# Two-layer graph attention network over 200,000 edges sorted by node

A Trainium2 kernel in raw Bass, and a series of changes to it. Each change is traced through the code, then its result is given.

The kernel works in phases, each with its own block and semaphores: projection and sorting, building of steps, edge scores, softmax numerators, aggregation, node update, a second attention, and a final normalisation. The edge phases run G = 416 groups of U = 4 steps; each step pairs up to 128 edges with one of 98 blocks of nodes. The GpSimd queue gathers neighbour rows by indirect DMA into RING = 6 slots, the scalar and vector engines build one-hot matrices, and the tensor engine multiplies them into two PSUM buffers chosen by `g % 2`. The vector engine reads those buffers and, in `aggregate` and `attend`, adds them into `node_tab`. Counting semaphores such as `picked`, `picked_used`, `summed` and `added` tell each engine when a buffer is full or free.

## The inputs

The reference program's inputs, by name, type and shape:

~~~text
x: float32 [12500, 256]
src: int32 [200000]
dst: int32 [200000]
edge_type_64: int32 [200000]
L0_gnn_query_emb: float32 [256]
L0_gnn_Wq: float32 [256, 256]
L0_gnn_bq: float32 [256]
L0_gnn_Wk: float32 [256, 256]
L0_gnn_bk: float32 [256]
L0_gnn_Wv: float32 [256, 256]
L0_gnn_bv: float32 [256]
L0_gnn_rel_w: float32 [64, 64]
L0_gnn_Wo: float32 [256, 256]
L0_gnn_bo: float32 [256]
L0_gnn_gamma: float32 [256]
L0_gnn_beta: float32 [256]
L1_gnn_W1: float32 [256, 256]
L1_gnn_b1: float32 [256]
L1_gnn_W2: float32 [256, 256]
L1_gnn_b2: float32 [256]
L1_gnn_wa1: float32 [256]
L1_gnn_ba1: float32 [1]
L1_gnn_wa2: float32 [256]
L1_gnn_ba2: float32 [1]
~~~

## The kernel

This version passes the check below. Parts that the changes do not touch are left out, as marked.

~~~python
import concourse.bass as bass
from concourse import mybir
from contextlib import ExitStack
fp32 = mybir.dt.float32
bf16 = mybir.dt.bfloat16
i32 = mybir.dt.int32
ALU = mybir.AluOpType
ACT = mybir.ActivationFunctionType
AX = mybir.AxisListType
P = 128
N = 12500
E = 200000
D = 256
H = 4
DH = D // H
R = 64
NB = -(-N // P)
LAST_ROWS = N - (NB - 1) * P
T = -(-E // P)
U = 4
V = 4
TURN = U * V
LAG = 2
RING = 6
G = -(-(T + NB - 1) // TURN) * V
QUARTER = G // 4
S = G * U
BANKS = -(-S // 512)
C = S // P
AW = D + H
XW = D + 4
LOGN = 18
F = (1 << LOGN) // P
NODE_BITS = 14
NODE_MASK = (1 << NODE_BITS) - 1
KEY_BIAS = 1 << 30
PAD_NODE = NB * P - 1
EPS = 1e-5
LOWEST = -1.0e30
# ... lines 40 to 84 left out
def early(b, n=2):
    return isinstance(b, int) and b < n
def skewed(eng, stages, step=None):
# ... lines 88 to 90 left out
    def turn(i, w):
        for lag, stage in stages:
            if not isinstance(i, int) or 0 <= i - lag < NB:
                stage(i - lag, (w - lag) % 4)
    for i in range(first):
        turn(i, i % 4)
# ... lines 97 to 107 left out
def blocks_of(nc, eng, places, g):
    at = (g % QUARTER) * U
    return nc.values_load_multi_w_load_instructions(
        places[g // QUARTER * 32:g // QUARTER * 32 + 1, at:at + U], engines=[eng.engine], min_val=0, max_val=NB - 1,
        skip_runtime_bounds_check_because="the merged order of tiles and blocks ends at the last block")[1]
def gnn_kernel(nc, x, src, dst, edge_type, query, wq, bq, wk, bk, wv, bv, rel_w, wo, bo, gamma, beta,
               w1, b1, w2, b2, wa1, ba1, wa2, ba2, out):
    with ExitStack() as ctx:
        def sb(name, shape, dt=fp32):
            return ctx.enter_context(nc.sbuf_tensor(name, shape, dt))
        def dram(name, shape, dt=fp32):
            return nc.dram_tensor(name, shape, dt, kind="Internal").ap()
        t = {}
        t["k_rows"] = dram("k_rows", (N, D))
        t["v_rows"] = dram("v_rows", (N, D))
        t["x1_rows"] = dram("x1_rows", (N, D))
        t["xj_rows"] = dram("xj_rows", (N, XW))
        t["sorted_keys"] = dram("sorted_keys", (1 << LOGN,), i32)
        t["node_tab"] = sb("node_tab", [P, NB * AW])
        t["ident"] = sb("ident", [P, P])
        t["ident_h"] = sb("ident_h", [P, P], bf16)
        t["iota"] = sb("iota", [P, P])
        t["ones"] = sb("ones", [P, P])
        t["ones_h"] = sb("ones_h", [P, P], bf16)
        for layer in range(2):
            t[f"other{layer}"] = sb(f"other{layer}", [P, S], i32)
            t[f"local{layer}"] = sb(f"local{layer}", [P, S])
            t[f"places{layer}"] = sb(f"places{layer}", [P, S // 4], i32)
        t["rel"] = sb("rel", [P, S])
        t["what"] = t["rel"][:, :].bitcast(bf16).rearrange("p (n s) -> p n s", n=2)
        t["score"] = sb("score", [P, S * H])
        t["a1_tab"] = sb("a1_tab", [P, NB])
        t["x"], t["src"], t["dst"], t["edge_type"], t["out"] = x, src, dst, edge_type, out
# ... lines 141 to 148 left out
def project_and_sort(nc, t, query, wq, bq, wk, bk, wv, bv):
    x, tab, ident, ones = t["x"], t["node_tab"], t["ident"], t["ones"]
    with ExitStack() as ctx:
        def sb(name, shape, dt=fp32):
            return ctx.enter_context(nc.sbuf_tensor(name, shape, dt))
        def sem(name):
            return ctx.enter_context(nc.semaphore(name))
# ... lines 156 to 169 left out
        ps_xt = ctx.enter_context(nc.psum_tensor("ps_xt", [P, 2, P], fp32))
        ps_q = ctx.enter_context(nc.psum_tensor("ps_q", [P, D], fp32))
        ps_kv = [ctx.enter_context(nc.psum_tensor(f"ps_kv{u}", [P, 2 * D], fp32)) for u in range(2)]
        ps_flip = ctx.enter_context(nc.psum_tensor("ps_flip", [P, 4, 512], fp32))
# ... lines 174 to 251 left out
        def _(act):
            act.wait_ge(weights_in, 7 * 16)
            nc.scalar.mul(q01[:, :], q_col[:, :], 0.1).then_inc(q01_ready, 1)
            act.wait_ge(q01_ready, 1)
            def enhance(b, u):
                act.wait_ge(xt_ready, b + 1)
                for c in range(2):
                    last = nc.scalar.activation(enh[u][:, c, :], ps_xt[:, c, :], ACT.Identity, bias=q01[:, c:c + 1])
                last.then_inc(enh_ready, 1)
            def evacuate(b, u):
                act.wait_ge(mm_done, b + 1)
                if not early(b):
                    act.wait_ge(kv_stored[u], (b - u) * 16)
                nc.scalar.activation(tab[:, bass.ds(b * AW, D)], ps_q[:, :], ACT.Copy, scale=float(DH) ** -0.5)\
                    .then_inc(q_left, 1)
                nc.scalar.activation(kv_out[u][:, :], ps_kv[u][:, :], ACT.Copy).then_inc(evacuated, 1)
            enhance(0, 0)
            def body(b, u):
                if not (isinstance(b, int) and b == NB - 1):
                    enhance(b + 1, 1 - u)
                evacuate(b, u)
            def copy_flipped(r):
                for bank in range(4):
                    act.wait_ge(flipped, 4 * r + bank + 1)
                    nc.scalar.activation(keys[0][:, bank * 512:(bank + 1) * 512].bitcast(fp32),
                                         ps_flip[:, bank, :], ACT.Copy).then_inc(flip_copied, 1)
            pairs_and_flips(act, body, copy_flipped)
# ... lines 279 to 283 left out
            def transpose(b, u):
                pe.wait_ge(x_loaded[u], (b - u) * 8 + 16)
                for c in range(2):
                    last = nc.tensor.transpose(ps_xt[:, c, :], x_in[u][:, c * P:(c + 1) * P], ident[:, :])
                last.then_inc(xt_ready, 1)
# ... lines 289 to 372 left out
def build_steps(nc, t):
    with ExitStack() as ctx:
        def sb(name, shape, dt=fp32):
            return ctx.enter_context(nc.sbuf_tensor(name, shape, dt))
        def sem(name):
            return ctx.enter_context(nc.semaphore(name))
# ... lines 379 to 391 left out
        ps_tile = ctx.enter_context(nc.psum_tensor("ps_tile", [P, BANKS * 4, P], fp32))
        ps_val = [ctx.enter_context(nc.psum_tensor(f"ps_val{k}", [P, 4, P], fp32)) for k in range(BANKS)]
# ... lines 394 to 405 left out
        def _(sp):
            sp.wait_ge(pads_set, 1)
            for n in names[0]:
                a = t[n]
                sp.dma_start(raw[n][:, 0:full_c, :], a[0:full_c * P * P].rearrange("(c q e) -> q c e", q=P, e=P)).then_inc(edges_in, 16)
                sp.dma_start(raw[n][0:full_q, full_c, :],
                             a[full_c * P * P:(full_c * P + full_q) * P].rearrange("(q e) -> q e", e=P)).then_inc(edges_in, 16)
                sp.dma_start(raw[n][full_q:full_q + 1, full_c, 0:rest],
                             a[E - rest:E].rearrange("(q e) -> q e", q=1)).then_inc(edges_in, 16)
            sp.dma_start(raw["key"][:, :, :], t["sorted_keys"][0:C * P * P].rearrange("(c q e) -> q c e", q=P, e=P))\
                .then_inc(edges_in, 16)
        @block.gpsimd
        def _(pool):
            step = Serial(pool, pool_step)
            for n, pad in zip(names[0], (PAD_NODE, 0, 0)):
                step(nc.gpsimd.memset(raw[n][:, full_c:C, :], pad))
            pool.sem_inc(pads_set, 1)
            step(nc.gpsimd.iota(iota_p[:, :], [[1, P]], base=P, channel_multiplier=0,
                                allow_small_or_imprecise_dtypes=True))
            step(nc.gpsimd.iota(partition[:, :], [[P, 2]], base=0, channel_multiplier=1,
                                allow_small_or_imprecise_dtypes=True))
            step(nc.gpsimd.memset(tile_end[:, 0, 0:1], -1.0))
            pool.sem_inc(ids_set, 1)
        @block.scalar
        def _(act):
            act.wait_ge(edges_in, (3 * 3 + 1) * 16)
            for a in arrays[0][1:]:
                nc.scalar.copy(a[:, :, :].bitcast(fp32), a[:, :, :]).then_inc(far_ready, 1)
            for n, (layer, v, chunks) in enumerate(fills):
                if v > 0:
                    into = t["what"][:, 1, :] if v == 2 else t[f"other{layer}"]
                    act.wait_ge(val_ready, n + 1)
                    nc.scalar.copy(into[:, chunks[0] * P:(chunks[-1] + 1) * P].rearrange("p (c s) -> p c s", s=P),
                                   ps_val[n % BANKS][:, 0:len(chunks), :]).then_inc(val_left[n % BANKS], 1)
        @block.vector
        def _(dve):
# ... lines 442 to 482 left out
            store_places(0)
            step(dve.tensor_scalar(t["what"][:, 0, :], t["local0"][:, :], -1.0, float(P), ALU.max, ALU.min))
            find_hits(1)
            store_places(1)
            find_places(1)
        @block.tensor
        def _(pe):
            for layer in range(2):
                pe.wait_ge(before_ready, layer + 1)
                if layer:
                    pe.wait_ge(tile_left, 1)
                for j in range(BANKS):
                    chunks = range(j * 4, min(C, j * 4 + 4))
                    for k in range(2):
                        last = nc.tensor.matmul(ps_tile[:, chunks[0]:chunks[-1] + 1, :], t["ones_h"][:, :],
                                                before[:, chunks[0]:chunks[-1] + 1, k, :], start=(k == 0), stop=(k == 1))
                last.then_inc(tile_ready, 1)
                pe.wait_ge(hit_ready, layer + 1)
                if layer == 0:
                    pe.wait_ge(far_ready, 2)
                for n, (l, v, chunks) in enumerate(fills):
                    if l == layer:
                        if n >= BANKS:
                            pe.wait_ge(val_left[n % BANKS], n // BANKS)
                        for c in chunks:
                            near = [c - 1, c] if c else [c]
                            for a in near:
                                last = nc.tensor.matmul(ps_val[n % BANKS][:, c - chunks[0], :], arrays[layer][v][:, a, :].bitcast(fp32),
                                                        hit[:, c, a - c + 1, :], start=(a == near[0]), stop=(a == c))
                        last.then_inc(val_ready, 1)
def edge_scores(nc, t, rel_w):
    with ExitStack() as ctx:
        def sb(name, shape, dt=fp32):
            return ctx.enter_context(nc.sbuf_tensor(name, shape, dt))
        def pb(name, shape, dt=fp32):
            return ctx.enter_context(nc.psum_tensor(name, shape, dt))
        def sem(name):
            return ctx.enter_context(nc.semaphore(name))
        rel_in = sb("rel_in", [R, DH])
        rel_02 = sb("rel_02", [R, DH])
        rows = [sb(f"s_rows{u}", [P, U, D]) for u in range(RING)]
        prod = sb("prod", [P, U, D])
        what = t["what"]
        minus_p = sb("minus_p", [P, 1])
        apart = [sb(f"apart{u}", [P, 2, U, P], bf16) for u in range(2)]
        hot = [sb(f"hot{u}", [P, 2, U, P]) for u in range(2)]
        ps_what = [pb(f"ps_what{u}", [P, 2, U, P], bf16) for u in range(2)]
        ps_q = [pb(f"ps_q{u}", [P, U, D]) for u in range(2)]
        ps_rel = [pb(f"ps_rel{u}", [P, U, DH]) for u in range(2)]
        weights_in, rel_ready = sem("rel_in_sem"), sem("rel_ready")
        rows_in, rows_used = [sem(f"s_rows_in{u}") for u in range(RING)], sem("s_rows_used")
        minus_ready, turned, apart_ready, hot_ready = (sem(f"s_{n}") for n in ("minus_ready", "turned", "apart_ready", "hot_ready"))
        picked, picked_used, scored = sem("s_picked"), sem("s_picked_used"), sem("s_scored")
        block = ctx.enter_context(nc.Block())
        @block.sync
        def _(sp):
            sp.dma_start(rel_in[:, :], rel_w).then_inc(weights_in, 16)
        @block.gpsimd
        def _(pool):
            nc.gpsimd.iota(minus_p[:, :], [[1, 1]], base=0, channel_multiplier=-1,
                           allow_small_or_imprecise_dtypes=True).then_inc(minus_ready, 1)
            for g in range(G):
                if g >= RING:
                    pool.wait_ge(rows_used, g - RING + 1)
                for k in range(U):
                    pool.indirect_dma_start(out=rows[g % RING][:, k, :], out_offset=None, in_=t["k_rows"],
                                            in_offset=bass.IndirectOffsetOnAxis(ap=t["other0"][:, g * U + k:g * U + k + 1], axis=0))\
                        .then_inc(rows_in[g % RING], 16)
        @block.scalar
        def _(act):
            act.wait_ge(weights_in, 16)
            nc.scalar.mul(rel_02[:, :], rel_in[:, :], 0.2).then_inc(rel_ready, 1)
            act.wait_ge(minus_ready, 1)
            for g in range(G):
                act.wait_ge(turned, g + 1)
                nc.scalar.activation(apart[g % 2][:, :, :, :], ps_what[g % 2][:, :, :, :], ACT.Abs,
                                     bias=minus_p[:, 0:1]).then_inc(apart_ready, 1)
                act.wait_ge(apart_ready, g + 1)
                if g >= 2:
                    act.wait_ge(picked, g - 1)
                nc.scalar.activation(hot[g % 2][:, :, :, :], apart[g % 2][:, :, :, :], ACT.Relu,
                                     scale=-1.0, bias=t["ones"][:, 0:1]).then_inc(hot_ready, 1)
        @block.vector
        def _(dve):
            for g in range(G):
                by_head = rows[g % RING][:, :, :].rearrange("p k (h d) -> p k h d", h=H)
                dve.wait_ge(picked, g + 1)
                dve.wait_ge(rows_in[g % RING], 16 * U * (g // RING + 1))
                if g:
                    dve.wait_ge(scored, g)
                dve.tensor_tensor(prod[:, :, :].rearrange("p k (h d) -> p k h d", h=H), by_head,
                                  ps_rel[g % 2][:, :, :].unsqueeze(2).broadcast_to([P, U, H, DH]), ALU.add).then_inc(rows_used, 1)
                dve.wait_ge(rows_used, g + 1)
                dve.tensor_tensor(prod[:, :, :], prod[:, :, :], ps_q[g % 2][:, :, :], ALU.mult).then_inc(picked_used, 1)
                dve.wait_ge(picked_used, g + 1)
                dve.tensor_reduce(t["score"][:, g * U * H:(g + 1) * U * H],
                                  prod[:, :, :].rearrange("p k (h d) -> p (k h) d", h=H), AX.X, ALU.add).then_inc(scored, 1)
            dve.wait_ge(scored, G)
        @block.tensor
        def _(pe):
            def spread(g):
                if g >= 2:
                    pe.wait_ge(apart_ready, g - 1)
                for n in range(2):
                    for k in range(U):
                        number = what[:, n, g * U + k:g * U + k + 1].broadcast_to([P, P])
                        last = nc.tensor.transpose(ps_what[g % 2][:, n, k, :], number, t["ident_h"][:, :])
                last.then_inc(turned, 1)
            pe.wait_ge(rel_ready, 1)
            spread(0)
            for g in range(G):
                blocks = blocks_of(nc, pe, t["places0"], g)
                if g + 1 < G:
                    spread(g + 1)
                pe.wait_ge(hot_ready, g + 1)
                if g >= 2:
                    pe.wait_ge(picked_used, g - 1)
                for k in range(U):
                    nc.tensor.matmul(ps_rel[g % 2][:, k, :], hot[g % 2][0:R, 1, k, :], rel_02[:, :], start=True, stop=True)
                for k in range(U):
                    last = nc.tensor.matmul(ps_q[g % 2][:, k, :], hot[g % 2][:, 0, k, :],
                                            t["node_tab"][:, bass.ds(blocks[k] * AW, D)], start=True, stop=True)
                last.then_inc(picked, 1)
def softmax_numerators(nc, t):
    with ExitStack() as ctx:
        def sb(name, shape, dt=fp32):
            return ctx.enter_context(nc.sbuf_tensor(name, shape, dt))
        def sem(name):
            return ctx.enter_context(nc.semaphore(name))
        W = S * H
        tab = t["node_tab"]
        y, fwd, bwd = tab[:, 0:W], tab[:, W:2 * W], tab[:, 2 * W:3 * W]
        loc, valid, pen = (tab[:, 3 * W + k * S:3 * W + (k + 1) * S] for k in range(3))
        score = t["score"]
        def by_edge(v):
            return v.rearrange("q (c e) -> q c e", e=P)
        def by_head(v):
            return v.rearrange("q (c h e) -> q c h e", h=H, e=P)
        def all_heads(v):
            return by_edge(v).unsqueeze(2).broadcast_to([P, C, H, P])
        restart = sb("restart", [P, W + 1])
        differs = by_edge(fwd[:, 0:S])
        ends = sb("ends", [P, 4, C, H])
        rows = [score[0:H, k * S:(k + 1) * S] for k in range(4)]
        cont = sb("cont", [H, S + 1])
        reach = t["rel"][0:H, :]
        carry = [v[0:H, :] for v in (valid, pen)]
        ps_y = [ctx.enter_context(nc.psum_tensor(f"ps_y{u}", [P, H, P], fp32)) for u in range(2)]
        ps_rows = ctx.enter_context(nc.psum_tensor("ps_rows", [P, 4 * 512], fp32))
        ps_carry = ctx.enter_context(nc.psum_tensor("ps_carry", [P, 2, C, H], fp32))
# ... lines 633 to 639 left out
        def _(pe):
            ident = t["ident"]
            for c in range(C):
                last = nc.tensor.transpose(ps_rows[:, c * P:(c + 1) * P], t["local0"][:, c * P:(c + 1) * P], ident[:, :])
            last.then_inc(loc_turned, 1)
            for c in range(C):
                if c >= 2:
                    pe.wait_ge(y_copied, c - 1)
                s = score[:, c * P * H:(c + 1) * P * H].rearrange("p (s h) -> p h s", h=H)
                for h in range(H):
                    last = nc.tensor.transpose(ps_y[c % 2][:, h, :], s[:, h, :], ident[:, :])
                last.then_inc(y_turned, 1)
            pe.wait_ge(ends_ready, 1)
            pe.wait_ge(loc_copied, 1)
            for k in range(4):
                if k:
                    pe.wait_ge(ends_copied, k)
                for c in range(C):
                    last = nc.tensor.transpose(ps_rows[0:H, c * P:(c + 1) * P], ends[:, k, c, :], ident[:, :])
                last.then_inc(ends_turned, 1)
            pe.wait_ge(carry_ready, 1)
# ... lines 661 to 672 left out
        def _(pool):
            pool.wait_ge(less_max, 1)
            nc.gpsimd.memset(tab[:, 2 * W:], 0.0)
        @block.scalar
        def _(act):
            act.wait_ge(loc_turned, 1)
            nc.scalar.copy(loc, ps_rows[:, 0:S]).then_inc(loc_copied, 1)
            for c in range(C):
                act.wait_ge(y_turned, c + 1)
                nc.scalar.copy(by_head(y)[:, c, :, :], ps_y[c % 2][:, :, :]).then_inc(y_copied, 1)
            act.wait_ge(differs_ready, 1)
            nc.scalar.activation(by_head(restart[:, 0:W])[:, :, :, 1:P], differs[:, :, 1:P].unsqueeze(2).broadcast_to([P, C, H, P - 1]),
                                 ACT.Copy, scale=LOWEST).then_inc(restart_ready, 1)
            for k in range(4):
                act.wait_ge(ends_turned, k + 1)
                nc.scalar.copy(rows[k], ps_rows[0:H, 0:S]).then_inc(ends_copied, 1)
            for c in range(C):
                act.wait_ge(w_turned, c + 1)
                nc.scalar.activation(score[:, c * P * H:(c + 1) * P * H].rearrange("p (s h) -> p h s", h=H), ps_y[c % 2][:, :, :],
                                     ACT.Exp).then_inc(w_copied, 1)
            act.wait_ge(w_copied, C)
# ... lines 694 to 750 left out
def aggregate(nc, t):
    with ExitStack() as ctx:
        def sb(name, shape, dt=fp32):
            return ctx.enter_context(nc.sbuf_tensor(name, shape, dt))
        def sem(name):
            return ctx.enter_context(nc.semaphore(name))
        tab = t["node_tab"]
        rows = [sb(f"a_rows{u}", [P, U, D]) for u in range(RING)]
        hot = [sb(f"a_hot{u}", [P, U, P]) for u in range(2)]
        terms = [sb(f"a_terms{u}", [P, U, AW]) for u in range(2)]
        ps_sum = [ctx.enter_context(nc.psum_tensor(f"ps_sum{u}", [P, U, 512], fp32)) for u in range(2)]
        rows_in, rows_used = [sem(f"a_rows_in{u}") for u in range(RING)], sem("a_rows_used")
        hot_ready, weights_ready, summed, added = sem("a_hot_ready"), sem("a_weights_ready"), sem("a_summed"), sem("a_added")
        cleared = sem("a_cleared")
        block = ctx.enter_context(nc.Block())
        @block.gpsimd
        def _(pool):
            for g in range(G):
                if g >= RING:
                    pool.wait_ge(rows_used, g - RING + 1)
                for k in range(U):
                    pool.indirect_dma_start(out=rows[g % RING][:, k, :], out_offset=None, in_=t["v_rows"],
                                            in_offset=bass.IndirectOffsetOnAxis(ap=t["other0"][:, g * U + k:g * U + k + 1], axis=0))\
                        .then_inc(rows_in[g % RING], 16)
        @block.scalar
        def _(act):
            for g in range(G):
                if g >= 2:
                    act.wait_ge(summed, g - 1)
                nc.scalar.copy(terms[g % 2][:, :, D:AW],
                               t["score"][:, g * U * H:(g + 1) * U * H].rearrange("p (k h) -> p k h", h=H))\
                    .then_inc(weights_ready, 1)
        @block.vector
        def _(dve):
            def weigh(g):
                if g >= 2:
                    dve.wait_ge(summed, g - 1)
                local = t["local0"][:, g * U:(g + 1) * U].unsqueeze(2).broadcast_to([P, U, P])
                dve.tensor_tensor(hot[g % 2][:, :, :], t["iota"][:, :].unsqueeze(1).broadcast_to([P, U, P]), local, ALU.is_equal)\
                    .then_inc(hot_ready, 1)
                dve.wait_ge(rows_in[g % RING], 16 * U * (g // RING + 1))
                weight = t["score"][:, g * U * H:(g + 1) * U * H].rearrange("p (k h) -> p k h", h=H)
                dve.tensor_tensor(terms[g % 2][:, :, 0:D].rearrange("p k (h d) -> p k h d", h=H),
                                  rows[g % RING][:, :, :].rearrange("p k (h d) -> p k h d", h=H),
                                  weight.unsqueeze(3).broadcast_to([P, U, H, DH]), ALU.mult).then_inc(rows_used, 1)
            def add(g):
                blocks = blocks_of(nc, dve, t["places0"], g)
                dve.wait_ge(summed, g + 1)
                for k in range(U):
                    acc = tab[:, bass.ds(blocks[k] * AW, AW)]
                    if g * U + k:
                        dve.wait_ge(added, g * U + k)
                    dve.tensor_tensor(acc, acc, ps_sum[g % 2][:, k, 0:AW], ALU.add).then_inc(added, 1)
            dve.memset(tab[:, 0:S * H], 0.0).then_inc(cleared, 1)
            dve.wait_ge(cleared, 1)
            for g in range(G):
                if g >= LAG:
                    add(g - LAG)
                weigh(g)
            for g in range(G - LAG, G):
                add(g)
            dve.wait_ge(added, G * U)
        @block.tensor
        def _(pe):
            for g in range(G):
                pe.wait_ge(hot_ready, g + 1)
                pe.wait_ge(weights_ready, g + 1)
                pe.wait_ge(rows_used, g + 1)
                if g >= 2:
                    pe.wait_ge(added, (g - 1) * U)
                for k in range(U):
                    last = nc.tensor.matmul(ps_sum[g % 2][:, k, 0:AW], hot[g % 2][:, k, :], terms[g % 2][:, k, :],
                                            start=True, stop=True)
                last.then_inc(summed, 1)
def update_nodes(nc, t, wo, bo, gamma, beta, w1, b1, w2, b2, wa1, ba1, wa2, ba2):
    with ExitStack() as ctx:
        def sb(name, shape, dt=fp32):
            return ctx.enter_context(nc.sbuf_tensor(name, shape, dt))
        def ring(name, shape):
            return [sb(f"{name}{u}", shape) for u in range(4)]
        def pb(name, shape):
            return ctx.enter_context(nc.psum_tensor(name, shape, fp32))
        def sem(name):
            return ctx.enter_context(nc.semaphore(name))
        tab, ident, ones_h = t["node_tab"], t["ident"], t["ones_h"]
        w_o, w_12 = sb("w_o", [P, 2, D]), sb("w_12", [P, 2, 2 * D])
        wide = {n: sb(f"wide_{n}", [P, D]) for n in ("gamma", "beta", "wa1", "wa2")}
# ... lines 838 to 841 left out
        x_in, v_in, xj = ring("n_x", [P, D]), ring("n_v", [P, D]), ring("n_xj", [P, XW])
        msg, y, z, x1 = ([t["score"][:, (4 * k + u) * D:(4 * k + u + 1) * D] for u in range(4)] for k in range(4))
        msg_t, x1_t = ring("n_msg_t", [P, 2, P]), ring("n_x1_t", [P, 2, P])
        h02, small = ring("n_h02", [P, 2 * D]), ring("n_small", [P, 48])
        junk, eps, zero = sb("junk", [P, D]), sb("n_eps", [P, 1]), sb("n_zero", [P, 1])
        ps_t = [pb(f"ps_t{k}", [P, 2, P]) for k in range(2)]
        ps_o = [pb(f"ps_o{k}", [P, D]) for k in range(2)]
        ps_h = [pb(f"ps_h{k}", [P, 2 * D]) for k in range(2)]
        weights_in, v_loaded, x_loaded = sem("n_weights_in"), [sem(f"n_v_loaded{u}") for u in range(4)], [sem(f"n_x_loaded{u}") for u in range(4)]
        msg_ready, msg_turned, msg_t_ready, o_ready = sem("msg_ready"), sem("msg_turned"), sem("msg_t_ready"), sem("o_ready")
# ... lines 852 to 859 left out
        def _(sp):
# ... lines 861 to 865 left out
            for n, a in (("gamma", gamma), ("beta", beta), ("wa1", wa1), ("wa2", wa2)):
                sp.dma_start(wide[n][:, :], a.partition_broadcast(P)).then_inc(weights_in, 16)
            for k, a in enumerate((ba1, ba2)):
                sp.dma_start(ba[:, k:k + 1], a.partition_broadcast(P)).then_inc(weights_in, 16)
            def load_v(b, s):
                if not early(b, 4):
# ... lines 872 to 893 left out
        def _(pool):
            step = Serial(pool, pool_step, 4 * 2)
            for s in range(4):
                nc.gpsimd.memset(xj[s][:, D:XW], 0.0).then_inc(pads_set, 1)
            nc.gpsimd.memset(eps[:, :], EPS).then_inc(pads_set, 1)
            nc.gpsimd.memset(zero[:, :], 0.0).then_inc(pads_set, 1)
            pool.wait_ge(weights_in, 12 * 16)
            split_exactly(nc.gpsimd, step, b_row, b_part, b_rest)
            for k in range(3):
                pool.dma_start(b_parts[k:k + 1, :], b_part[k]).then_inc(b_parts_in, 16)
            def affine(b, s):
                pool.wait_ge(normed[0], b + 1)
                step(nc.gpsimd.tensor_tensor(z[s][:, :], y[s][:, :], wide["gamma"][:, :], ALU.mult))
                step(nc.gpsimd.tensor_tensor(z[s][:, :], z[s][:, :], wide["beta"][:, :], ALU.add))
                nc.gpsimd.tensor_tensor(z[s][:, :], z[s][:, :], x_in[s][:, :], ALU.add).then_inc(z_ready, 1)
            skewed(pool, [(4, affine)], step)
        @block.scalar
        def _(act):
# ... lines 912 to 928 left out
            def copy_x1_t(b, s):
                act.wait_ge(x1_turned, b + 1)
                nc.scalar.copy(x1_t[s][:, :, :], ps_t[1][:, :, :]).then_inc(x1_t_ready, 1)
            def copy_msg_t(b, s):
                act.wait_ge(msg_turned, b + 1)
                nc.scalar.copy(msg_t[s][:, :, :], ps_t[0][:, :, :]).then_inc(msg_t_ready, 1)
            def fifth(b, s):
                act.wait_ge(h_ready, b + 1)
# ... lines 937 to 941 left out
        def _(pe):
# ... lines 943 to 958 left out
            def project_x1(b, s):
# ... lines 960 to 962 left out
                for c in range(2):
                    nc.tensor.matmul(ps_h[s % 2][:, :], x1_t[s][:, c, :], w_12[:, c, :], start=(c == 0), stop=False)
                nc.tensor.matmul(ps_h[s % 2][:, :], ones_h[0:3, :], b_parts[:, D:3 * D], start=False, stop=True).then_inc(h_ready, 1)
            def project_msg(b, s):
                pe.wait_ge(msg_t_ready, b + 1)
                if not early(b):
                    pe.wait_ge(var_ready[0], b - 1)
                for c in range(2):
                    nc.tensor.matmul(ps_o[s % 2][:, :], msg_t[s][:, c, :], w_o[:, c, :], start=(c == 0), stop=False)
                nc.tensor.matmul(ps_o[s % 2][:, :], ones_h[0:3, :], b_parts[:, 0:D], start=False, stop=True).then_inc(o_ready, 1)
            skewed(pe, [(2, turn_msg), (3, project_msg), (6, turn_x1), (7, project_x1)])
        @block.vector
        def _(dve):
# ... lines 976 to 999 left out
            def message(b, s):
                m, acc = small[s], tab[:, bass.ds(b * AW, D)]
                den = tab[:, bass.ds(b * AW + D, H)]
                dve.wait_ge(v_loaded[s], (b - s) * 4 + 16 if not isinstance(b, int) else 16 * (b // 4 + 1))
                dve.tensor_scalar(m[:, 0:H], den, 0.0, None, ALU.is_equal)
                step(dve.tensor_scalar(m[:, H:2 * H], den, 0.5, None, ALU.max))
                step(dve.reciprocal(m[:, H:2 * H], m[:, H:2 * H]))
                step(dve.tensor_tensor(msg[s][:, :].rearrange("p (h d) -> p h d", h=H), acc.rearrange("p (h d) -> p h d", h=H),
                                       m[:, H:2 * H].unsqueeze(2).broadcast_to([P, H, DH]), ALU.mult))
                dve.scalar_tensor_tensor(msg[s][:, :], v_in[s][:, :], m[:, 0:1], msg[s][:, :], ALU.mult, ALU.add).then_inc(msg_ready, 1)
            def scores(b, s):
# ... lines 1011 to 1021 left out
def attend(nc, t):
    with ExitStack() as ctx:
        def sb(name, shape, dt=fp32):
            return ctx.enter_context(nc.sbuf_tensor(name, shape, dt))
        def sem(name):
            return ctx.enter_context(nc.semaphore(name))
        tab = t["node_tab"]
        rows = [sb(f"t_rows{u}", [P, U, XW]) for u in range(RING)]
        hot = [sb(f"t_hot{u}", [P, U, P]) for u in range(4)]
        node_hot = [sb(f"t_node_hot{u}", [P, U, P]) for u in range(2)]
        hot_att = [sb(f"t_hot_att{u}", [P, U, P]) for u in range(2)]
        logit = [sb(f"t_logit{u}", [P, U]) for u in range(2)]
        att = [sb(f"t_att{u}", [P, U]) for u in range(2)]
        ps_hot = ctx.enter_context(nc.psum_tensor("ps_hot", [P, U, P], fp32))
        ps_a1 = [ctx.enter_context(nc.psum_tensor(f"ps_a1{u}", [P, U], fp32)) for u in range(2)]
        ps_sum = [ctx.enter_context(nc.psum_tensor(f"ps_xsum{u}", [P, U, D], fp32)) for u in range(2)]
        rows_in = [sem(f"t_rows_in{u}") for u in range(RING)]
        hot_ready, turned, turned_copied, a1_ready = sem("t_hot_ready"), sem("t_turned"), sem("t_turned_copied"), sem("t_a1_ready")
        logit_ready, att_ready, hot_att_ready, summed, added = sem("logit_ready"), sem("att_ready"), sem("hot_att_ready"), sem("t_summed"), sem("t_added")
        block = ctx.enter_context(nc.Block())
        @block.gpsimd
        def _(pool):
            for g in range(G):
                if g >= RING:
                    pool.wait_ge(summed, g - RING + 1)
                for k in range(U):
                    pool.indirect_dma_start(out=rows[g % RING][:, k, :], out_offset=None, in_=t["xj_rows"],
                                            in_offset=bass.IndirectOffsetOnAxis(ap=t["other1"][:, g * U + k:g * U + k + 1], axis=0))\
                        .then_inc(rows_in[g % RING], 16)
        @block.scalar
        def _(act):
            def weigh(g):
                act.wait_ge(logit_ready, g + 1)
                nc.scalar.activation(att[g % 2][:, :], logit[g % 2][:, :], ACT.Sigmoid).then_inc(att_ready, 1)
                act.wait_ge(att_ready, g + 1)
                if g >= 2:
                    act.wait_ge(summed, g - 1)
                for k in range(U):
                    last = nc.scalar.activation(hot_att[g % 2][:, k, :], hot[g % 4][:, k, :], ACT.Copy, scale=att[g % 2][:, k:k + 1])
                last.then_inc(hot_att_ready, 1)
            for g in range(G):
                act.wait_ge(turned, g + 1)
                if g >= 2:
                    act.wait_ge(a1_ready, g - 1)
                nc.scalar.copy(node_hot[g % 2][:, :, :], ps_hot[:, :, :]).then_inc(turned_copied, 1)
                if g:
                    weigh(g - 1)
            weigh(G - 1)
        @block.vector
        def _(dve):
            def encode(g):
                if g >= 4:
                    dve.wait_ge(hot_att_ready, g - 3)
                local = t["local1"][:, g * U:(g + 1) * U].unsqueeze(2).broadcast_to([P, U, P])
                dve.tensor_tensor(hot[g % 4][:, :, :], t["iota"][:, :].unsqueeze(1).broadcast_to([P, U, P]), local, ALU.is_equal)\
                    .then_inc(hot_ready, 1)
            def add_logits(g):
                dve.wait_ge(rows_in[g % RING], 16 * U * (g // RING + 1))
                dve.wait_ge(a1_ready, g + 1)
                dve.tensor_tensor(logit[g % 2][:, :], ps_a1[g % 2][:, :], rows[g % RING][:, :, D], ALU.add).then_inc(logit_ready, 1)
            def add(g):
                blocks = blocks_of(nc, dve, t["places1"], g)
                dve.wait_ge(summed, g + 1)
                for k in range(U):
                    acc = tab[:, bass.ds(blocks[k] * AW, D)]
                    if g * U + k:
                        dve.wait_ge(added, g * U + k)
                    dve.tensor_tensor(acc, acc, ps_sum[g % 2][:, k, :], ALU.add).then_inc(added, 1)
            encode(0)
            encode(1)
            for g in range(G):
                if g + 2 < G:
                    encode(g + 2)
                add_logits(g)
                if g >= LAG:
                    add(g - LAG)
            for g in range(G - LAG, G):
                add(g)
            dve.wait_ge(added, G * U)
        @block.tensor
        def _(pe):
            def turn_hot(g):
                pe.wait_ge(hot_ready, g + 1)
                if g:
                    pe.wait_ge(turned_copied, g)
                for k in range(U):
                    last = nc.tensor.transpose(ps_hot[:, k, :], hot[g % 4][:, k, :], t["ident"][:, :])
                last.then_inc(turned, 1)
            def sum_up(g):
                pe.wait_ge(hot_att_ready, g + 1)
                if g >= 2:
                    pe.wait_ge(added, (g - 1) * U)
                for k in range(U):
                    last = nc.tensor.matmul(ps_sum[g % 2][:, k, :], hot_att[g % 2][:, k, :], rows[g % RING][:, k, 0:D], start=True, stop=True)
                last.then_inc(summed, 1)
            turn_hot(0)
            for g in range(G):
                blocks = blocks_of(nc, pe, t["places1"], g)
                if g + 1 < G:
                    turn_hot(g + 1)
                pe.wait_ge(turned_copied, g + 1)
                if g >= 2:
                    pe.wait_ge(logit_ready, g - 1)
                for k in range(U):
                    last = nc.tensor.matmul(ps_a1[g % 2][:, k:k + 1], node_hot[g % 2][:, k, :],
                                            t["a1_tab"][:, bass.ds(blocks[k], 1)], start=True, stop=True)
                last.then_inc(a1_ready, 1)
                if g:
                    sum_up(g - 1)
            sum_up(G - 1)
def finish(nc, t):
    with ExitStack() as ctx:
        def ring(name, shape):
            return [ctx.enter_context(nc.sbuf_tensor(f"{name}{u}", shape, fp32)) for u in range(4)]
        def sem(name):
            return ctx.enter_context(nc.semaphore(name))
        tab = t["node_tab"]
        x1, y, small = ring("f_x1", [P, D]), ring("f_y", [P, D]), ring("f_small", [P, 16])
        eps, eps_set = ctx.enter_context(nc.sbuf_tensor("f_eps", [P, 1], fp32)), sem("f_eps_set")
        loaded, stored = [sem(f"f_loaded{u}") for u in range(4)], [sem(f"f_stored{u}") for u in range(4)]
        var_ready, std_ready, scale_ready, normed, dve_step = sem("f_var"), sem("f_std"), sem("f_scale"), sem("f_normed"), sem("f_dve_step")
        dve_turn = sem("f_turn")
        block = ctx.enter_context(nc.Block())
        @block.sync
        def _(sp):
            def load(b, s):
                if not early(b, 4):
                    sp.wait_ge(var_ready, b - 3)
                r = rows_of(b)
                sp.dma_start(x1[s][0:r, :], t["x1_rows"][bass.ds(b * P, r), :]).then_inc(loaded[s], 16)
            def store(b, s):
                r = rows_of(b)
                sp.wait_ge(normed, b + 1)
                sp.dma_start(t["out"][bass.ds(b * P, r), :], y[s][0:r, :]).then_inc(stored[s], 16)
            skewed(sp, [(0, load), (4, store)])
            for s in range(4):
                sp.wait_ge(stored[s], 16 * len(range(s, NB, 4)))
        @block.scalar
        def _(act):
            act.wait_ge(eps_set, 1)
            def sqrt(b, s):
                act.wait_ge(var_ready, b + 1)
                nc.scalar.activation(small[s][:, 8:9], small[s][:, 7:8], ACT.Sqrt, bias=eps[:, 0:1]).then_inc(std_ready, 1)
            def normalise(b, s):
                act.wait_ge(scale_ready, b + 1)
                nc.scalar.activation(y[s][:, :], y[s][:, :], ACT.Identity, scale=small[s][:, 9:10], bias=small[s][:, 10:11]).then_inc(normed, 1)
            skewed(act, [(3, normalise), (2, sqrt)])
        @block.vector
        def _(dve):
            dve.memset(eps[:, :], EPS).then_inc(eps_set, 1)
            step = Serial(dve, dve_step, 4 * 3)
            def stats(b, s):
                m = small[s]
                dve.wait_ge(loaded[s], (b - s) * 4 + 16 if not isinstance(b, int) else 16 * (b // 4 + 1))
                if not early(b, 4):
                    dve.wait_ge(stored[s], (b - s) * 4 if not isinstance(b, int) else 16 * (b // 4))
                step(dve.scalar_tensor_tensor(y[s][:, :], x1[s][:, :], 2.0, tab[:, bass.ds(b * AW, D)], ALU.mult, ALU.add))
                step(dve.bn_stats(m[:, 0:6], y[s][:, :]))
                dve.sem_inc(dve_turn, 1)
                dve.bn_aggr(m[:, 6:8], m[:, 0:6]).then_inc(var_ready, 1)
            def scale(b, s):
                m = small[s]
                dve.wait_ge(std_ready, b + 1)
                step(dve.reciprocal(m[:, 9:10], m[:, 8:9]))
                dve.scalar_tensor_tensor(m[:, 10:11], m[:, 6:7], -1.0, m[:, 9:10], ALU.mult, ALU.mult).then_inc(scale_ready, 1)
            skewed(dve, [(2, stats), (3, scale)], step)
_INS = ["x", "src", "dst", "edge_type_64", "L0_gnn_query_emb", "L0_gnn_Wq", "L0_gnn_bq", "L0_gnn_Wk", "L0_gnn_bk",
        "L0_gnn_Wv", "L0_gnn_bv", "L0_gnn_rel_w", "L0_gnn_Wo", "L0_gnn_bo", "L0_gnn_gamma", "L0_gnn_beta",
        "L1_gnn_W1", "L1_gnn_b1", "L1_gnn_W2", "L1_gnn_b2", "L1_gnn_wa1", "L1_gnn_ba1", "L1_gnn_wa2", "L1_gnn_ba2"]
def kernel(**inputs):
# ... lines 1192 to 1196 left out
    for name in _INS:
        a = _np.ascontiguousarray(inputs[name])
        arrays[f"in_{name}"] = a
        args.append(nc.dram_tensor(f"in_{name}", a.shape, mybir.dt.from_np(a.dtype), kind="ExternalInput").ap())
    out = nc.dram_tensor("out", (N, D), fp32, kind="ExternalOutput").ap()
# ... lines 1202 to 1205 left out
~~~

## The check

Each version is built for the chip and then run in the instruction-level simulator with its race detector on. The run must end, and the outputs must be finite and agree with the reference within bounds. A version can fail by a data race (a PSUM bank conflict among them), a semaphore race, a deadlock, NaN or inf, wrong values, a read of memory that it has not written, or a refusal by the build. The simulator fills memory that was never written with NaN and refuses most reads of bytes that still belong to an earlier tile.

## Change 1, to the kernel above

~~~diff
--- before.py
+++ after.py
@@ -594,9 +594,11 @@
                 blocks = blocks_of(nc, pe, t["places0"], g)
                 if g + 1 < G:
                     spread(g + 1)
-                pe.wait_ge(hot_ready, g + 1)
                 if g >= 2:
                     pe.wait_ge(picked_used, g - 1)
+                for _ in range(3):
+                    nc.tensor.matmul(ps_q[g % 2][:, 0, :], t["ident"][:, :], t["node_tab"][:, 0:D], start=True, stop=True)
+                pe.wait_ge(hot_ready, g + 1)
                 for k in range(U):
                     nc.tensor.matmul(ps_rel[g % 2][:, k, :], hot[g % 2][0:R, 1, k, :], rel_02[:, :], start=True, stop=True)
                 for k in range(U):
@@ -816,8 +818,6 @@
                 pe.wait_ge(hot_ready, g + 1)
                 pe.wait_ge(weights_ready, g + 1)
                 pe.wait_ge(rows_used, g + 1)
-                if g >= 2:
-                    pe.wait_ge(added, (g - 1) * U)
                 for k in range(U):
                     last = nc.tensor.matmul(ps_sum[g % 2][:, k, 0:AW], hot[g % 2][:, k, :], terms[g % 2][:, k, :],
                                             start=True, stop=True)
~~~

The change issues three extra matmuls into `ps_q[g % 2][:, 0, :]` ahead of the `hot_ready` wait in `edge_scores`, and drops the tensor engine's wait on `added` in `aggregate`. Two things are to be checked: whether `picked_used` covers every earlier read of the `ps_q` half being overwritten, and whether the remaining waits order the reads of `ps_sum` in `add(g - 2)` before its matmuls at `g`.

In `edge_scores` the vector engine reads `ps_q[g % 2]` in the `ALU.mult` that carries `then_inc(picked_used, 1)`. That half was last read by group g - 2, whose increment is number g - 1, and `pe.wait_ge(picked_used, g - 1)` now stands ahead of the three extra matmuls. Groups 0 and 1 have no earlier reader. The real product for `k = 0`, later in the tensor engine's order and with `start=True`, overwrites slot 0 before `picked` counts.

In `aggregate` the vector engine runs `add(g - LAG)` and then `weigh(g)`, with LAG = 2. `weigh(g)` issues the comparison that raises `hot_ready` to g + 1, then the product that raises `rows_used` to g + 1, and the tensor engine waits for both. Inside `add(g - 2)` the waits on `added` finish three additions before the fourth. The fourth sits directly ahead of the comparison in a strict FIFO queue, and the Trainium skill, "VectorE: DVE Perf Modes", says that the next operation waits for the pipe to empty, or starts earlier if nothing holds it. In either case the comparison streams through the one pipe behind the fourth addition, so the addition's PSUM reads are over before the comparison completes. They are therefore over before either count arrives, and the matmuls at g follow them.

Verdict: it passes the check.

Result: the version passed the check.

## Change 2, to the kernel above

~~~diff
--- before.py
+++ after.py
@@ -1108,9 +1108,11 @@
                     last = nc.tensor.transpose(ps_hot[:, k, :], hot[g % 4][:, k, :], t["ident"][:, :])
                 last.then_inc(turned, 1)
             def sum_up(g):
-                pe.wait_ge(hot_att_ready, g + 1)
                 if g >= 2:
                     pe.wait_ge(added, (g - 1) * U)
+                for k in range(2):
+                    nc.tensor.matmul(ps_sum[g % 2][:, k, :], t["ident"][:, :], t["score"][:, 0:D], start=True, stop=True)
+                pe.wait_ge(hot_att_ready, g + 1)
                 for k in range(U):
                     last = nc.tensor.matmul(ps_sum[g % 2][:, k, :], hot_att[g % 2][:, k, :], rows[g % RING][:, k, 0:D], start=True, stop=True)
                 last.then_inc(summed, 1)
~~~

In `attend`, the change makes `sum_up` wait on `added` first and then issue two extra matmuls of `ident` and `score` into `ps_sum[g % 2]` before its wait on `hot_att_ready`. Two things are to be checked: whether `add(g - 2)` has finished reading `ps_sum[g % 2]` when the extra matmuls write it, and whether `score[:, 0:D]` is written beforehand and left alone throughout `attend`.

Each of the four additions in `add(g)` reads one slot of `ps_sum[g % 2]` and carries `then_inc(added, 1)`. The last addition of `add(g - 2)` has index (g - 2) * 4 + 3, so it brings the count to (g - 1) * 4. `pe.wait_ge(added, (g - 1) * U)` stands before the two extra matmuls, so all four reads are complete when slots 0 and 1 are written. The other half, which `add(g - 1)` may be reading, lies in other banks. The four real matmuls follow with `start=True`. The Trainium skill, "TensorE: Matmul & The Clock Gate", states that matmuls complete in program order, so they replace both extra results before `summed` counts.

`score[:, 0:D]` is columns 0 to 255. The `ACT.Exp` of chunk `c = 0` in `softmax_numerators` fills columns 0 to 511, and `update_nodes` later uses columns 0 to 255 as `msg[0]`, written on all 128 partitions. The instructions of `attend` write `rows`, `hot`, `node_hot`, `hot_att`, `logit`, `att`, `tab` and PSUM, so the operand stays fixed while it is read.

Verdict: it passes the check.

Result: the version passed the check.

## Change 3, on top of change 2

~~~diff
--- before.py
+++ after.py
@@ -571,7 +571,7 @@
                 if g:
                     dve.wait_ge(scored, g)
                 dve.tensor_tensor(prod[:, :, :].rearrange("p k (h d) -> p k h d", h=H), by_head,
-                                  ps_rel[g % 2][:, :, :].unsqueeze(2).broadcast_to([P, U, H, DH]), ALU.add).then_inc(rows_used, 1)
+                                  ps_rel[g % 2][:, 0:U, :].unsqueeze(2).broadcast_to([P, U, H, DH]), ALU.add).then_inc(rows_used, 1)
                 dve.wait_ge(rows_used, g + 1)
                 dve.tensor_tensor(prod[:, :, :], prod[:, :, :], ps_q[g % 2][:, :, :], ALU.mult).then_inc(picked_used, 1)
                 dve.wait_ge(picked_used, g + 1)
@@ -813,11 +813,13 @@
         @block.tensor
         def _(pe):
             for g in range(G):
+                if g >= 2:
+                    pe.wait_ge(added, (g - 1) * U)
+                for k in range(6):
+                    nc.tensor.matmul(ps_sum[g % 2][:, k % U, 0:AW], t["ident"][:, :], t["score"][:, 0:AW], start=True, stop=True)
                 pe.wait_ge(hot_ready, g + 1)
                 pe.wait_ge(weights_ready, g + 1)
                 pe.wait_ge(rows_used, g + 1)
-                if g >= 2:
-                    pe.wait_ge(added, (g - 1) * U)
                 for k in range(U):
                     last = nc.tensor.matmul(ps_sum[g % 2][:, k, 0:AW], hot[g % 2][:, k, :], terms[g % 2][:, k, :],
                                             start=True, stop=True)
~~~

The change spells the `ps_rel` slice as `0:U`, and in `aggregate` moves the `added` wait to the top of the loop, followed by six extra matmuls into `ps_sum[g % 2]`. Two things are to be checked: whether the `added` count covers all reads of `ps_sum[g % 2]` by `add(g - 2)`, and whether each extra result is overwritten by the real matmuls before `summed` lets it be read.

The slice `0:U` of `ps_rel` names the same four slots as `:`, since the tensor is `[P, U, DH]`.

In `aggregate`, `add(g - 2)` reads the four slots of `ps_sum[g % 2]` in four additions, each with `then_inc(added, 1)`. Before it, groups 0 to g - 3 gave (g - 2) * 4 increments, so its last one makes (g - 1) * 4. The tensor engine waits for that count at the top of the loop, before the first extra matmul, so every read of this half has completed. The wait cannot block the loop: `add(g - 2)` needs `summed` at g - 1, which the tensor engine raised two groups earlier.

The extra matmuls go to slots `k % U`, that is 0, 1, 2, 3, 0, 1, columns `0:AW`. They increment nothing, so the vector engine is not told of them. The four real matmuls come next on the same engine, write columns `0:AW` of all four slots with `start=True`, and complete after the extras because matmuls complete in program order. Only the last real one raises `summed`, so `add(g)` reads real sums alone.

Verdict: it passes the check.

Result: the version passed the check.

## Change 4, on top of change 2

~~~diff
--- before.py
+++ after.py
@@ -594,9 +594,11 @@
                 blocks = blocks_of(nc, pe, t["places0"], g)
                 if g + 1 < G:
                     spread(g + 1)
-                pe.wait_ge(hot_ready, g + 1)
                 if g >= 2:
                     pe.wait_ge(picked_used, g - 1)
+                for _ in range(3):
+                    nc.tensor.matmul(ps_q[g % 2][:, 0, :], t["ident"][:, :], t["node_tab"][:, 0:D], start=True, stop=True)
+                pe.wait_ge(hot_ready, g + 1)
                 for k in range(U):
                     nc.tensor.matmul(ps_rel[g % 2][:, k, :], hot[g % 2][0:R, 1, k, :], rel_02[:, :], start=True, stop=True)
                 for k in range(U):
@@ -813,11 +815,13 @@
         @block.tensor
         def _(pe):
             for g in range(G):
+                if g >= 2:
+                    pe.wait_ge(added, (g - 1) * U)
+                for k in range(6):
+                    nc.tensor.matmul(ps_sum[g % 2][:, k % U, 0:AW], t["ident"][:, :], t["score"][:, 0:AW], start=True, stop=True)
                 pe.wait_ge(hot_ready, g + 1)
                 pe.wait_ge(weights_ready, g + 1)
                 pe.wait_ge(rows_used, g + 1)
-                if g >= 2:
-                    pe.wait_ge(added, (g - 1) * U)
                 for k in range(U):
                     last = nc.tensor.matmul(ps_sum[g % 2][:, k, 0:AW], hot[g % 2][:, k, :], terms[g % 2][:, k, :],
                                             start=True, stop=True)
~~~

The change adds three matmuls into `ps_q[g % 2]` before the `hot_ready` wait in `edge_scores`, and six into `ps_sum[g % 2]` in `aggregate`, behind an `added` wait moved to the loop's top. Two things are to be checked: whether `picked_used` frees `ps_q[g % 2]` before the extra writes, and whether `added` frees all of `ps_sum[g % 2]` before the extra writes there.

In `edge_scores` the reader of `ps_q[g % 2]` is the `ALU.mult` of each group, with `then_inc(picked_used, 1)`. Groups 0 to g - 2 make g - 1 increments, and the tensor engine passes `pe.wait_ge(picked_used, g - 1)` before the three extra matmuls. The vector engine may then still be reading for group g - 1, but from the other half: each half is 4 * 256 * 4 = 4,096 bytes, two banks of its own. The real matmul for `k = 0` rewrites slot 0 with `start=True` before `picked` counts.

In `aggregate` the four additions of `add(g - 2)` read the four slots of `ps_sum[g % 2]` and bring `added` to (g - 1) * 4. The wait for that count now opens the loop body, ahead of the six extra matmuls into slots 0, 1, 2, 3, 0, 1. They write columns `0:AW`, as do the four real matmuls that follow with `start=True`. Matmuls complete in program order and only the last real one raises `summed`, so each extra result is gone before `add(g)` may read.

Verdict: it passes the check.

Result: the version passed the check.

## Change 5, to the kernel above

~~~diff
--- before.py
+++ after.py
@@ -813,6 +813,10 @@
         @block.tensor
         def _(pe):
             for g in range(G):
+                if g >= 2:
+                    pe.wait_ge(added, (g - 1) * U)
+                for k in range(6):
+                    nc.tensor.matmul(ps_sum[g % 2][:, k % U, 0:AW], t["ident"][:, :], t["score"][:, 0:AW], start=True, stop=True)
                 pe.wait_ge(hot_ready, g + 1)
                 pe.wait_ge(weights_ready, g + 1)
                 pe.wait_ge(rows_used, g + 1)
~~~

At the top of the tensor engine's loop in `aggregate`, the change adds a wait on `added` and six matmuls of `ident` and `score` into `ps_sum[g % 2]`, keeping the later waits. Two things are to be checked: whether that wait covers every read of `ps_sum[g % 2]` by `add(g - 2)`, and whether `score[:, 0:AW]` is fully written before `aggregate` and unchanged during it.

`add(g - 2)` issues four additions, one per slot of `ps_sum[g % 2]`, each with `then_inc(added, 1)`. The group starts from a count of (g - 2) * 4 and ends at (g - 1) * 4, the value in the new `pe.wait_ge(added, (g - 1) * U)`. All four reads are complete before the first extra matmul. The later wait asks for the same count and passes at once. Groups 0 and 1 need no wait, since their halves have no earlier reader in this phase. The real matmuls write columns `0:AW` of all four slots with `start=True` after the extras, in program order, before `summed` rises.

`score[:, 0:AW]` is columns 0 to 259. The `ACT.Exp` for `c = 0` in `softmax_numerators` writes columns 0 to 511 on all partitions, and the scalar engine then waits `w_copied` to C = 13. In `aggregate`, `t["score"]` is the source of the copy into `terms` and of the multiplication by `weight`; the outputs are `rows`, `hot`, `terms`, `tab` and PSUM. The tensor engine therefore reads written, unchanging bytes.

Verdict: it passes the check.

Result: the version passed the check.

## Change 6, to the kernel above

~~~diff
--- before.py
+++ after.py
@@ -21,7 +21,7 @@
 V = 4
 TURN = U * V
 LAG = 2
-RING = 6
+RING = 5
 G = -(-(T + NB - 1) // TURN) * V
 QUARTER = G // 4
 S = G * U
@@ -122,6 +122,7 @@
         t["v_rows"] = dram("v_rows", (N, D))
         t["x1_rows"] = dram("x1_rows", (N, D))
         t["xj_rows"] = dram("xj_rows", (N, XW))
+        t["what_rows"] = dram("what_rows", (2, S, P), bf16)
         t["sorted_keys"] = dram("sorted_keys", (1 << LOGN,), i32)
         t["node_tab"] = sb("node_tab", [P, NB * AW])
         t["ident"] = sb("ident", [P, P])
@@ -524,19 +525,31 @@
         prod = sb("prod", [P, U, D])
         what = t["what"]
         minus_p = sb("minus_p", [P, 1])
-        apart = [sb(f"apart{u}", [P, 2, U, P], bf16) for u in range(2)]
+        apart = [sb(f"apart{u}", [P, 2, U, P], bf16) for u in range(4)]
         hot = [sb(f"hot{u}", [P, 2, U, P]) for u in range(2)]
-        ps_what = [pb(f"ps_what{u}", [P, 2, U, P], bf16) for u in range(2)]
+        stage = [z[:, :, :, :].rearrange("p n k e -> p (n k e)").bitcast(bf16)[:, 0:S].rearrange("p (c e) -> p c e", e=P) for z in hot]
         ps_q = [pb(f"ps_q{u}", [P, U, D]) for u in range(2)]
+        ps_what = [z[:, :, :].rearrange("p k d -> p (k d)").bitcast(bf16)[:, 0:S].rearrange("p (c e) -> p c e", e=P) for z in ps_q]
         ps_rel = [pb(f"ps_rel{u}", [P, U, DH]) for u in range(2)]
         weights_in, rel_ready = sem("rel_in_sem"), sem("rel_ready")
         rows_in, rows_used = [sem(f"s_rows_in{u}") for u in range(RING)], sem("s_rows_used")
         minus_ready, turned, apart_ready, hot_ready = (sem(f"s_{n}") for n in ("minus_ready", "turned", "apart_ready", "hot_ready"))
+        staged, stored, spread_in = sem("s_staged"), sem("s_stored"), [sem(f"s_spread_in{u}") for u in range(4)]
         picked, picked_used, scored = sem("s_picked"), sem("s_picked_used"), sem("s_scored")
         block = ctx.enter_context(nc.Block())
         @block.sync
         def _(sp):
             sp.dma_start(rel_in[:, :], rel_w).then_inc(weights_in, 16)
+            for n in range(2):
+                sp.wait_ge(staged, n + 1)
+                sp.dma_start(t["what_rows"][n, :, :].rearrange("(c p) e -> p c e", p=P), stage[n]).then_inc(stored, 16)
+            sp.wait_ge(stored, 32)
+            for g in range(G):
+                if g >= 4:
+                    sp.wait_ge(hot_ready, g - 3)
+                sp.dma_start(apart[g % 4][:, :, :, :].rearrange("p n k e -> p n (k e)"),
+                             t["what_rows"][:, g * U:(g + 1) * U, :].rearrange("n k e -> n (k e)").partition_broadcast(P))\
+                    .then_inc(spread_in[g % 4], 16)
         @block.gpsimd
         def _(pool):
             nc.gpsimd.iota(minus_p[:, :], [[1, 1]], base=0, channel_multiplier=-1,
@@ -553,14 +566,17 @@
             act.wait_ge(weights_in, 16)
             nc.scalar.mul(rel_02[:, :], rel_in[:, :], 0.2).then_inc(rel_ready, 1)
             act.wait_ge(minus_ready, 1)
+            for n in range(2):
+                act.wait_ge(turned, n + 1)
+                nc.scalar.copy(stage[n], ps_what[n][:, :, :]).then_inc(staged, 1)
             for g in range(G):
-                act.wait_ge(turned, g + 1)
-                nc.scalar.activation(apart[g % 2][:, :, :, :], ps_what[g % 2][:, :, :, :], ACT.Abs,
+                act.wait_ge(spread_in[g % 4], 16 * (g // 4 + 1))
+                nc.scalar.activation(apart[g % 4][:, :, :, :], apart[g % 4][:, :, :, :], ACT.Abs,
                                      bias=minus_p[:, 0:1]).then_inc(apart_ready, 1)
                 act.wait_ge(apart_ready, g + 1)
                 if g >= 2:
                     act.wait_ge(picked, g - 1)
-                nc.scalar.activation(hot[g % 2][:, :, :, :], apart[g % 2][:, :, :, :], ACT.Relu,
+                nc.scalar.activation(hot[g % 2][:, :, :, :], apart[g % 4][:, :, :, :], ACT.Relu,
                                      scale=-1.0, bias=t["ones"][:, 0:1]).then_inc(hot_ready, 1)
         @block.vector
         def _(dve):
@@ -580,20 +596,13 @@
             dve.wait_ge(scored, G)
         @block.tensor
         def _(pe):
-            def spread(g):
-                if g >= 2:
-                    pe.wait_ge(apart_ready, g - 1)
-                for n in range(2):
-                    for k in range(U):
-                        number = what[:, n, g * U + k:g * U + k + 1].broadcast_to([P, P])
-                        last = nc.tensor.transpose(ps_what[g % 2][:, n, k, :], number, t["ident_h"][:, :])
+            for n in range(2):
+                for c in range(C):
+                    last = nc.tensor.transpose(ps_what[n][:, c, :], what[:, n, c * P:(c + 1) * P], t["ident_h"][:, :])
                 last.then_inc(turned, 1)
             pe.wait_ge(rel_ready, 1)
-            spread(0)
             for g in range(G):
                 blocks = blocks_of(nc, pe, t["places0"], g)
-                if g + 1 < G:
-                    spread(g + 1)
                 pe.wait_ge(hot_ready, g + 1)
                 if g >= 2:
                     pe.wait_ge(picked_used, g - 1)
~~~

The change transposes `what` once, stores it to `what_rows`, broadcasts each group into a four-deep `apart` by DMA, and sets `RING` to 5. Two things are to be checked: whether `ps_what` and `stage`, now views of `ps_q` and `hot`, are fully consumed before those buffers are rewritten, and whether `stored`, `spread_in` and `hot_ready` order every write and read of `what_rows` and `apart`.

`ps_what[n]` is the first 1,664 bf16 of `ps_q[n]`, and `stage[n]` the same span of `hot[n]`. Thirteen transposes fill each `ps_what[n]` and raise `turned`; the scalar engine copies it to `stage[n]` and raises `staged`; the sync queue stores it and adds 16 to `stored`. All loads stand behind `sp.wait_ge(stored, 32)`, reached only when both stores have landed. The first `ACT.Relu` into `hot` comes after the wait on `spread_in[0]`, so it follows both stores. The first product into `ps_q` waits for `hot_ready` at 1, so it follows both copies.

`what_rows[n, s, e]` holds `what[e, n, s]`, so each broadcast load gives every partition the rows that `spread` gave. Slot `g % 4` is reloaded after `sp.wait_ge(hot_ready, g - 3)`, which the `ACT.Relu` of group g - 4, its last reader, satisfies. The scalar engine waits 16 * (g // 4 + 1) on that slot's own semaphore before the in-place `ACT.Abs`, and `apart_ready` orders that before the `ACT.Relu`.

Two more `apart` tiles cost 4,096 bytes per partition, exactly what the sixth `rows` slot gave back.

Verdict: it passes the check.

Result: the version passed the check.
